# A change to a kernel

A Trainium2 kernel in raw Bass for eight cores. Each change is traced through the code before it is run; then its result is given, and at the end why.

## The inputs

From the reference program:

~~~python
kernel_name = 'mk_seq_postln_d1_jaxref_4096_76ff36'
def setup_inputs(seed: int = 0):
    np.random.seed(seed)
    _w = jnp.asarray
    def _L0_attn_setup():
        import jax, jax.numpy as jnp
        import numpy as np
        HIDDEN = 4096
        N_HEADS = 32
        N_KV_HEADS = 8
        HEAD_DIM = HIDDEN // N_HEADS
        N_REP = N_HEADS // N_KV_HEADS
        KV_DIM = N_KV_HEADS * HEAD_DIM
        def _kaiming_uniform(key, out_f, in_f):
            bound = 1.0 / np.sqrt(in_f)
            return jax.random.uniform(key, (out_f, in_f), jnp.float32, -bound, bound)
        def bitnet_linear(x, weight, scale_param):
            s = jnp.maximum(jnp.mean(jnp.abs(weight), axis=1), 1e-08)
            binary_w = jnp.sign(weight / s[:, None])
            y = jnp.einsum('bsi,oi->bso', x, binary_w)
            y = y * (s * scale_param)[None, None, :]
            return jnp.nan_to_num(y, nan=0.0, posinf=1000000.0, neginf=-1000000.0)
        key = jax.random.key(seed)
        ks = jax.random.split(key, 5)
        return {'hidden_states': jax.random.normal(ks[0], (1, 2048, HIDDEN), jnp.float32), 'q_weight': _kaiming_uniform(ks[1], HIDDEN, HIDDEN), 'q_scale': jnp.ones((HIDDEN,), jnp.float32), 'k_weight': _kaiming_uniform(ks[2], KV_DIM, HIDDEN), 'k_scale': jnp.ones((KV_DIM,), jnp.float32), 'v_weight': _kaiming_uniform(ks[3], KV_DIM, HIDDEN), 'v_scale': jnp.ones((KV_DIM,), jnp.float32), 'o_weight': _kaiming_uniform(ks[4], HIDDEN, HIDDEN), 'o_scale': jnp.ones((HIDDEN,), jnp.float32)}
    _L0_attn_in = _L0_attn_setup()
    def _L0_ffn_setup():
        import jax, jax.numpy as jnp
        import numpy as np
        B, S, D_IN, D_OUT = (2, 2048, 4096, 4096)
        E, K, R = (8, 2, 16)
        SCALING = 32.0 / 16.0
        key = jax.random.key(seed)
        ks = jax.random.split(key, 6)
        x = jax.random.normal(ks[0], (B, S, D_IN), dtype=jnp.float32)
        gate_w = jax.random.normal(ks[1], (E, D_IN), dtype=jnp.float32) * 0.02
        base_w = jax.random.normal(ks[2], (D_OUT, D_IN), dtype=jnp.float32) * 0.02
        base_b = jax.random.normal(ks[3], (D_OUT,), dtype=jnp.float32) * 0.02
        lora_A = jax.random.normal(ks[4], (E, R, D_IN), dtype=jnp.float32) * 0.02
        lora_B = jax.random.normal(ks[5], (E, D_OUT, R), dtype=jnp.float32) * 0.02
        return {'x': x, 'gate_w': gate_w, 'base_w': base_w, 'base_b': base_b, 'lora_A': lora_A, 'lora_B': lora_B}
    _L0_ffn_in = _L0_ffn_setup()
    _d = {
        "L0_attn_hidden_states": _L0_attn_in["hidden_states"],
        "L0_attn_q_weight": _L0_attn_in["q_weight"],
        "L0_attn_q_scale": _L0_attn_in["q_scale"],
        "L0_attn_k_weight": _L0_attn_in["k_weight"],
        "L0_attn_k_scale": _L0_attn_in["k_scale"],
        "L0_attn_v_weight": _L0_attn_in["v_weight"],
        "L0_attn_v_scale": _L0_attn_in["v_scale"],
        "L0_attn_o_weight": _L0_attn_in["o_weight"],
        "L0_attn_o_scale": _L0_attn_in["o_scale"],
        "L0_ffn_gate_w": _L0_ffn_in["gate_w"],
        "L0_ffn_base_w": _L0_ffn_in["base_w"],
        "L0_ffn_base_b": _L0_ffn_in["base_b"],
        "L0_ffn_lora_A": _L0_ffn_in["lora_A"],
        "L0_ffn_lora_B": _L0_ffn_in["lora_B"],
    }
    _x0 = _d["L0_attn_hidden_states"]
    _d["L0_attn_hidden_states"] = jax.random.normal(jax.random.fold_in(jax.random.key(seed), 1), (4, 4096, 4096), dtype=_x0.dtype)
    del _x0
    return _d
~~~

## The kernel

This version passes the check below. Parts that the changes do not touch are left out, as marked.

~~~python
import numpy as np
import ml_dtypes
from contextlib import ExitStack
import concourse.bass as bass
import concourse.mybir as mybir
from concourse.bass_utils import run_bass_kernel_spmd
F32 = mybir.dt.float32
BF16 = mybir.dt.bfloat16
AF = mybir.ActivationFunctionType
ALU = mybir.AluOpType
AX = mybir.AxisListType
BF = ml_dtypes.bfloat16
D = 4096
S = 4096
T = 2048
H = 32
HK = 8
HD = 128
NQT = 4
NP = 16
NG = 8
RSQ = float(1.0 / np.sqrt(HD))
NQF = float(-0.5 * np.sqrt(HD))
NKF = float(-0.5 / np.sqrt(HD))
GROUPS = [4, 5, 6, 7, 1, 2, 3, 0]
class Ctx:
    pass
def sem(c, name):
    return c.st.enter_context(c.nc.semaphore(name))
def sems(c, name, n):
    return [sem(c, f"{name}{j}") for j in range(n)]
def dma_no(n, ring):
    return 16 * (n // ring + 1)
def declare(c):
    nc, st = c.nc, c.st
    def inp(name, shape, dt=F32):
        return nc.dram_tensor(name, shape, dt, kind="ExternalInput")
    def scr(name, shape, dt=BF16):
        return nc.dram_tensor(name, shape, dt, kind="Internal")
# ... lines 40 to 52 left out
    c.y = nc.dram_tensor("y", [NQT, 32, 128, 512], F32, kind="ExternalOutput")
# ... lines 54 to 63 left out
    c.A = st.enter_context(nc.sbuf_tensor("A", [128, 106400], BF16))
    a = c.A.ap()
    af = a.bitcast(F32)
    def b16(off, n):
        return a[:, off // 2:off // 2 + n]
    def f32(off, n):
        return af[:, off // 4:off // 4 + n]
# ... lines 71 to 101 left out
    c.PS = st.enter_context(nc.psum_tensor("PS", [128, 4096], F32))
    ps = c.PS.ap()
    c.bank = [ps[:, 512 * j:512 * j + 512] for j in range(8)]
    c.ps = ps
class KV:
    W_EACH = 20
# ... lines 108 to 147 left out
    def pieces(self, gi):
        a = 64 + self.W_EACH * (gi - 1)
        all_ = list(range(a, min(a + self.W_EACH, 64 + 136))) if gi else []
        return all_[:5], all_[5:13], all_[13:]
    def tiles(self, gi):
        return [t for t in range(5 * (gi - 1), min(5 * gi, 32))] if gi else []
    def misc(self, gi, what, j=0):
        order = {0: ["sk"] + [("n", a) for a in range(8)] + ["sv"]}
        n = 0
        for g in range(NG):
            seq = order.get(g) or ((["sq"] if g >= 2 else []) + [("n", a) for a in range(8)])
            if g == gi:
                return n + seq.index((what, j) if what == "n" else what)
            n += len(seq)
        return n
    def square(self, kc):
        return self.wqb[kc - 4][:, 0:512] if kc in (4, 5) else self.ksq[kc % 4]
def kv_sp(c, kv, sy):
# ... lines 166 to 168 left out
    def load_x(gi, dc):
        n = gi * 32 + dc
        if n >= 3:
            sy.wait_ge(kv.xc, n - 2)
        sy.dma_start(kv.xst[n % 3], c.x.ap()[GROUPS[gi], dc, :, :]).then_inc(kv.xl[n % 3], 16)
# ... lines 174 to 196 left out
    for gi in range(NG):
# ... lines 198 to 200 left out
        for dp in range(16):
            if gi + 1 < NG:
                load_x(gi + 1, 2 * dp)
                load_x(gi + 1, 2 * dp + 1)
            if dp % 2 and dp // 2 < len(t):
                load_w(t[dp // 2])
def kv_act(c, kv, s):
    def cast_x(gi, dc):
        n = gi * 32 + dc
        s.wait_ge(kv.xl[n % 3], dma_no(n, 3))
        if gi >= 1:
            if dc // 2 < 15:
                s.wait_ge(kv.xf, 15 * (gi - 1) + dc // 2 + 1)
            else:
                s.wait_ge(kv.out, 16 * gi)
            if dc == 0 and GROUPS[gi - 1] in (1, 2, 3):
                s.wait_ge(kv.xs, 64 * GROUPS[gi - 1])
        s.activation(c.XG[:, dc, :], kv.xst[n % 3], AF.Copy).then_inc(kv.xc, 1)
# ... lines 219 to 239 left out
    def square_k(gi, ko):
        kc = 8 * gi + ko
        s.wait_ge(kv.kd, kc + 1)
        if kc >= 6:
            g4, k4 = (kc - 4) // 8, (kc - 4) % 8
            s.wait_ge(kv.mm, kv.misc(g4, "n", k4) + 1)
        s.activation(kv.square(kc), kv.kev[kc % 3], AF.Square).then_inc(kv.ka, 1)
    def evac_v(gi, vi):
        n = 16 * gi + 8 + vi
        s.wait_ge(kv.out, n + 1)
        pv = 2 * gi + vi // 4
        if pv:
            s.wait_ge(kv.vs, 16 * pv)
        hf, ts = vi % 2, (vi // 2) % 2
        s.activation(kv.vev[:, 4 * hf:4 * hf + 4, ts, :],
                     c.bank[n % 6].rearrange("p (a b) -> p a b", a=4), AF.Copy).then_inc(kv.va, 1)
    s.wait_ge(kv.cst, 80)
    s.activation(c.gtb, kv.gtf, AF.Copy).then_inc(kv.gtc, 1)
# ... lines 258 to 278 left out
    for gi in range(1, NG):
# ... lines 280 to 284 left out
        for k in range(4, 12):
            if k - 4 < len(b):
                take_w(b[k - 4])
            if k < 8:
# ... lines 289 to 291 left out
        for dp in range(16):
            if gi + 1 < NG:
                cast_x(gi + 1, 2 * dp)
                cast_x(gi + 1, 2 * dp + 1)
            if dp % 2 and dp // 2 < len(t):
                take_w(t[dp // 2])
        evac_v(gi, 5)
        evac_v(gi, 7)
def kv_pe(c, kv, t):
    def bank_free(n):
        m = n - 6
        if m < 0:
            return
        gi, k = m // 16, m % 16
        if k < 8:
            t.wait_ge(kv.kd, 8 * gi + k + 1)
        elif k % 2 == 0:
            t.wait_ge(kv.vd, 4 * gi + (k - 8) // 2 + 1)
        else:
            t.wait_ge(kv.va, 4 * gi + (k - 8) // 2 + 1)
    def mm(gi, k, dc):
        b = c.bank[(16 * gi + k) % 6]
        if k < 8:
            return t.matmul(b, kv.WK[:, dc, k * 128:k * 128 + 128], c.XG[:, dc, :],
                            start=(dc == 0), stop=(dc == 31))
        ts, hf = (k - 8) // 2, k % 2
        return t.matmul(b, c.XG[:, dc, ts * 128:ts * 128 + 128],
                        kv.WV[:, dc, hf * 512:hf * 512 + 512], start=(dc == 0), stop=(dc == 31))
    def misc_bank(m):
        if m >= 2:
            t.wait_ge(kv.mr, m - 1)
        return c.bank[6 + m % 2]
    def norm(gi, ko):
        kc = 8 * gi + ko
        t.wait_ge(kv.ka, kc + 1)
        b = misc_bank(kv.misc(gi, "n", ko))
        t.matmul(b, c.onesb, kv.square(kc), start=True, stop=True).then_inc(kv.mm, 1)
    def scale_kv(acc, m):
        b = misc_bank(m)
        for k in range(8):
            last = t.matmul(b[:, k:k + 1], acc[:, k * 128:k * 128 + 128], c.onesf[:, 0:1],
                            start=True, stop=True)
        last.then_inc(kv.mm, 1)
    def scale_q(gi, m):
        b = misc_bank(m)
        ts = kv.tiles(gi)
        t.wait_ge(kv.aq, ts[-1] + 1)
        for j, tl in enumerate(ts):
            last = t.matmul(b[:, j:j + 1], kv.absq[tl % 8], c.onesf[:, 0:1], start=True, stop=True)
        last.then_inc(kv.mm, 1)
# ... lines 342 to 367 left out
    def scale_v():
        t.wait_ge(kv.wabs, 64)
        scale_kv(kv.accv, kv.misc(0, "sv"))
# ... lines 371 to 380 left out
                scale_q(gi - 1, kv.misc(gi, "sq"))
            norm(gi, k - 4)
        by_dc(gi, [12, 13, 14, 15], free_x=True)
    scale_q(NG - 1, kv.misc(NG, ""))
def kv_dve(c, kv, v):
    parts = [0]
    steps = [0]
    def step(i):
        steps[0] += 1
        i.then_inc(kv.scl, 1)
    def sums(n):
        v.wait_ge(kv.wl[n % 3], dma_no(n, 3))
        src = kv.wst[n % 3].rearrange("p (o j) -> p o j", j=2)
        acc = (kv.acck if n < 32 else kv.accv)[:, (n % 2) * 512:(n % 2) * 512 + 512]
        if n % 32 < 2:
            v.tensor_reduce(acc, src, AX.X, ALU.add,
                            apply_absolute_value=True).then_inc(kv.wabs, 1)
            return
        v.wait_ge(kv.wabs, n)
        parts[0] += 1
        v.tensor_reduce(kv.tmp, src, AX.X, ALU.add, apply_absolute_value=True).then_inc(kv.tab, 1)
        v.wait_ge(kv.tab, parts[0])
        v.tensor_tensor(acc, acc, kv.tmp, ALU.add).then_inc(kv.wabs, 1)
    def piece(n):
        m = n - 64
        if m >= 128:
            return
        tl, q = m // 4, m % 4
        if q == 0:
            v.wait_ge(kv.wabs, n)
            if tl:
                v.wait_ge(kv.aq, tl)
        v.wait_ge(kv.wl[n % 3], dma_no(n, 3))
        v.tensor_reduce(kv.absp[:, :, q], kv.wst[n % 3].rearrange("p (d o j) -> p o d j", d=4, j=2),
                        AX.XY, ALU.add, apply_absolute_value=True).then_inc(kv.wabs, 1)
        if q == 3:
            v.wait_ge(kv.wabs, n + 1)
            if tl >= 8:
                v.wait_ge(kv.mm, kv.misc((tl - 8) // 5 + 2, "sq") + 1)
            v.tensor_reduce(kv.absq[tl % 8], kv.absp, AX.X, ALU.add).then_inc(kv.aq, 1)
    def evac_k(gi, ko):
        n, kc = 16 * gi + ko, 8 * gi + ko
        v.wait_ge(kv.out, n + 1)
        if kc >= 3:
            v.wait_ge(kv.ks[kc % 3], dma_no(kc - 3, 3))
            v.wait_ge(kv.ka, kc - 2)
        v.tensor_scalar(kv.kev[kc % 3], c.bank[n % 6], c.sk[:, ko:ko + 1], None,
                        ALU.mult).then_inc(kv.kd, 1)
    def evac_v(gi, vi):
        n = 16 * gi + 8 + vi
        v.wait_ge(kv.out, n + 1)
        pv = 2 * gi + vi // 4
        if pv:
            v.wait_ge(kv.vs, 16 * pv)
        v.tensor_copy(kv.vev[:, 0:4, (vi // 2) % 2, :],
                      c.bank[n % 6].rearrange("p (a b) -> p a b", a=4)).then_inc(kv.vd, 1)
    def norm_max(gi, ko):
        m = kv.misc(gi, "n", ko)
        v.wait_ge(kv.mm, m + 1)
        v.tensor_reduce(c.KM[:, ko * 8 + gi:ko * 8 + gi + 1], c.bank[6 + m % 2], AX.X,
                        ALU.max).then_inc(kv.mr, 1)
    def scale_kv(m, col, out):
        v.wait_ge(kv.mm, m + 1)
        v.tensor_scalar(c.tmp8, c.bank[6 + m % 2][:, 0:8], 1.0 / 4096.0, 1e-8, ALU.mult,
                        ALU.max).then_inc(kv.mr, 1)
        v.wait_ge(kv.mr, m + 1)
        step(v.tensor_tensor(out, c.tmp8, col, ALU.mult))
        v.wait_ge(kv.scl, steps[0])
    def scale_q(gi, m):
        ts = kv.tiles(gi)
        n = len(ts)
        v.wait_ge(kv.mm, m + 1)
        v.tensor_scalar(c.tmp8[:, 0:n], c.bank[6 + m % 2][:, 0:n], 1.0 / 4096.0, 1e-8, ALU.mult,
                        ALU.max).then_inc(kv.mr, 1)
        v.wait_ge(kv.mr, m + 1)
        step(v.scalar_tensor_tensor(c.sq[:, ts[0]:ts[0] + n], c.tmp8[:, 0:n], RSQ,
                                    c.qsc[:, ts[0]:ts[0] + n], ALU.mult, ALU.mult))
        v.wait_ge(kv.scl, steps[0])
    v.wait_ge(kv.cst, 80)
    v.wait_ge(kv.gtc, 1)
    for n in range(32):
        sums(n)
    scale_kv(kv.misc(0, "sk"), c.ksc, c.sk)
    for ko in range(6):
        evac_k(0, ko)
    sums(32)
    sums(33)
    for d2 in range(1, 16):
        sums(32 + 2 * d2)
        sums(33 + 2 * d2)
        if d2 >= 6 and d2 % 2 == 0:
            norm_max(0, d2 // 2 - 3)
    norm_max(0, 5)
    evac_k(0, 6)
    evac_k(0, 7)
    evac_v(0, 0)
    evac_v(0, 2)
    norm_max(0, 6)
    norm_max(0, 7)
    scale_kv(kv.misc(0, "sv"), c.vsc, c.sv)
    evac_v(0, 4)
    evac_v(0, 6)
    for gi in range(1, NG):
        a, b, t = kv.pieces(gi)
        for n in a:
            piece(n)
        for ko in range(4):
            evac_k(gi, ko)
        for k in range(4, 12):
            if k - 4 < len(b):
                piece(b[k - 4])
            if k < 8:
                evac_k(gi, k)
            elif k % 2 == 0:
                evac_v(gi, k - 8)
            if k == 4 and gi >= 2:
                scale_q(gi - 1, kv.misc(gi, "sq"))
            norm_max(gi, k - 4)
        for n in t:
            piece(n)
        evac_v(gi, 4)
        evac_v(gi, 6)
    scale_q(NG - 1, kv.misc(NG, ""))
    v.wait_ge(kv.mr, kv.misc(NG, "") + 1)
    v.tensor_reduce(c.tmp8, c.KM.rearrange("p (a b) -> p a b", a=8), AX.X,
                    ALU.max).then_inc(kv.nk, 1)
    v.wait_ge(kv.nk, 1)
    v.tensor_scalar(c.nk, c.tmp8, NKF, None, ALU.mult).then_inc(kv.nk, 1)
def kv_pool(c, kv, g):
    def store_w(n):
        m = n - 64
        g.wait_ge(kv.ws, n + 1)
        src = kv.wqb[m % 2]
        if m < 128:
            dst = c.WQS.ap()[m // 4, :, (m % 4) * 1024:(m % 4) * 1024 + 1024]
        elif m < 132:
            dst = c.LAS.ap()[:, (m - 128) * 1024:(m - 128) * 1024 + 1024]
        else:
            dst = c.LBS.ap()[:, (m - 132) * 1024:(m - 132) * 1024 + 1024]
        g.dma_start(dst, src).then_inc(kv.wst_done[m % 2], 16)
    def store_k(gi, ko):
        kc, gr = 8 * gi + ko, GROUPS[gi]
        g.wait_ge(kv.kd, kc + 1)
        g.dma_start(c.KS.ap()[ko, gr // 2, :, (gr % 2) * 512:(gr % 2) * 512 + 512],
                    kv.kev[kc % 3]).then_inc(kv.ks[kc % 3], 16)
    def store_v(gi, half):
        gr = GROUPS[gi]
        g.wait_ge(kv.vd, 4 * gi + 2 * half + 2)
        g.wait_ge(kv.va, 4 * gi + 2 * half + 2)
        c8 = (gr % 2) * 4 + half * 2
        g.dma_start(c.VS.ap()[:, gr // 2, :, c8 * 128:c8 * 128 + 256].rearrange("h p d -> p h d"),
                    kv.vev.rearrange("p h t d -> p h (t d)")).then_inc(kv.vs, 16)
    def store_x(gi):
        for j in range(4):
            g.wait_ge(kv.xc, 32 * gi + 8 * j + 8)
            g.dma_start(c.XB.ap()[GROUPS[gi] - 1, :, j * 4096:j * 4096 + 4096],
                        c.XG[:, 8 * j:8 * j + 8, :].rearrange("p a b -> p (a b)")
                        ).then_inc(kv.xs, 16)
    for ko in range(8):
        store_k(0, ko)
    store_v(0, 0)
    store_v(0, 1)
    for gi in range(1, NG):
        a, b, t = kv.pieces(gi)
        if GROUPS[gi] in (1, 2, 3):
            store_x(gi)
        for n in a:
            store_w(n)
        for ko in range(4):
            store_k(gi, ko)
        for k in range(4, 12):
            if k - 4 < len(b):
                store_w(b[k - 4])
            if k < 8:
                store_k(gi, k)
        store_v(gi, 0)
        for n in t:
            store_w(n)
        store_v(gi, 1)
    for kc in range(61, 64):
        g.wait_ge(kv.ks[kc % 3], dma_no(kc, 3))
    g.wait_ge(kv.vs, 16 * 2 * NG)
    for m in (134, 135):
        g.wait_ge(kv.wst_done[m % 2], dma_no(m, 2))
    g.wait_ge(kv.xs, 64 * 3)
class Fill:
    def __init__(self, kind, qt, x, n):
        self.kind, self.qt, self.x, self.n = kind, qt, x, n
class Plan:
    LEN = {"Q": 32, "N": 1, "D": 2, "SO": 1, "O": 32, "S1": 1, "S2": 1, "G": 32, "L": 32, "T": 4,
           "F": 33}
    TAKEN = {"Q": "qa", "N": "nr", "D": "dl", "SO": "so", "O": "rt", "F": "rt", "S1": "s1",
             "G": "gl", "L": "lw", "T": "lo"}
    def __init__(self):
        self.fills = []
        self.toks = []
        self.later = []
        self.now = 0
        self.n_ln = 0
        self.bank, self.before, self.recent = [], [], [None, None]
        self.open = None
        self.order()
        self.weights()
        self.count()
    def fill(self, kind, qt, x):
        f = len(self.fills)
        self.fills.append(Fill(kind, qt, x, self.LEN[kind]))
        bank = 1 - self.bank[f - 1 if self.open is None else self.open] if f else 0
        self.bank.append(bank)
        self.before.append(self.recent[bank])
        self.recent[bank] = f
        return f
    def mm(self, f, a, b):
        self.toks.append(("M", f, a, b))
        if b < self.fills[f].n:
            self.open = f
            return
        if self.open == f:
            self.open = None
        kind = self.fills[f].kind
        if kind in ("O", "F"):
            self.due(2, ("SQ", f))
            self.due(4, ("AC", f))
        elif kind == "D":
            self.due(2, ("AO", self.fills[f].x))
        elif kind == "G":
            self.due(1, ("GE", f))
            self.due(2, ("GX", f))
    def whole(self, kind, qt, x):
        f = self.fill(kind, qt, x)
        self.mm(f, 0, self.fills[f].n)
    def due(self, steps, tok):
        self.later.append((self.now + steps, tok))
    def step(self, n=1):
        for _ in range(n):
            self.now += 1
            ready = [x for x in self.later if x[0] <= self.now]
            self.later = [x for x in self.later if x[0] > self.now]
            for _, tok in ready:
                self.toks.append(tok)
    def ln(self, which, qt, do):
        self.toks.append(("LN", self.n_ln, which, qt, do))
        if which == 0:
            self.due(1, ("XB", self.n_ln, qt, do))
        self.n_ln += 1
    def side(self, q, u):
        fills, stats, rows = [], [], []
        if q == 0:
            return fills, stats, rows
        a = 15 if q == 1 else 13
        b = 19
        p = q - 1
        if u < a:
            for do in range(32 * u // a, 32 * (u + 1) // a):
                if q == 1:
                    fills.append(("SO", p, do))
                fills.append(("O", p, do))
        if u >= b:
            if u == b:
                fills += [("G", p, 0), ("L", p, 0)]
            n = 32 - b
            for do in range(32 * (u - b) // n, 32 * (u - b + 1) // n):
                fills.append(("F", p, do))
        if u == a or (u == 0 and q >= 2):
            k = (p, 0) if u else (p - 1, 1)
            stats = [("S1", *k), ("S2", *k)]
        if a <= u < b:
            at = [32 * (j - 10) // (16 * (b - a) - 10) for j in range(16 * (u - a), 16 * (u - a) + 17)]
            rows = [(0, p, range(max(at[j], 0), max(at[j + 1], 0))) for j in range(16)]
        elif q >= 2 and 1 <= u < a:
            at = [32 * j // (16 * (a - 1)) for j in range(16 * (u - 1), 16 * (u - 1) + 17)]
            rows = [(1, p - 1, range(at[j], at[j + 1])) for j in range(16)]
        return fills, stats, rows
    def order(self):
        self.whole("Q", 0, 0)
        self.whole("N", 0, 0)
        self.toks.append(("S", 0))
        last = 32 * NQT
        for i in range(last):
            q, u = i // 32, i % 32
            fills, stats, rows = self.side(q, u)
            todo = [(k, a, b) for k, a, b in fills]
            first, end = 0, 16
            if i + 1 < last:
                at = 0
                if u == 31:
                    at = len(todo) // 2
                todo.insert(at, ("Q", (i + 1) // 32, i + 1))
            total = sum(self.LEN[k] for k, _, _ in todo)
            if total <= 40:
                first, end = (5, 13) if u == 31 else (0, 13)
            done, at, cur, pos = 0, 0, None, 0
            n_step = None
            for p in range(NP):
                g = 16 * i + p
                if g + 1 < 16 * last:
                    self.toks.append(("S", g + 1))
                if i and p == 3:
                    self.whole("D", (i - 1) // 32, i - 1)
                if n_step == p:
                    self.whole("N", (i + 1) // 32, i + 1)
                if stats and p == 6:
                    for kind, qt, x in stats:
                        self.whole(kind, qt, x)
                quota = total if p >= end - 1 else max(0, total * (p - first + 1) // (end - first))
                while done < quota:
                    if cur is None:
                        kind, qt, x = todo[at]
                        at += 1
                        cur, pos = self.fill(kind, qt, x), 0
                    n = min(self.fills[cur].n - pos, quota - done)
                    self.mm(cur, pos, pos + n)
                    pos += n
                    done += n
                    if pos == self.fills[cur].n:
                        if self.fills[cur].kind == "Q":
                            n_step = min(p + 2, 15)
                        elif self.fills[cur].kind == "G":
                            self.due(4, ("T+", self.fills[cur].qt))
                        cur = None
                self.toks.append(("V", g))
                if rows:
                    which, qt, dos = rows[p]
                    for do in dos:
                        self.ln(which, qt, do)
                self.step()
                self.gate_turn()
        self.tail()
    def gate_turn(self):
        for j in range(len(self.toks) - 1, -1, -1):
            if self.toks[j][0] == "T+":
                qt = self.toks.pop(j)[1]
                self.whole("T", qt, 0)
                return
            if self.toks[j][0] in ("S", "M"):
                return
    def unit(self, kind, qt, x):
        f = self.fill(kind, qt, x)
        n = self.fills[f].n
        for a in range(0, n, 8):
            b = n if a + 16 > n else a + 8
            self.mm(f, a, b)
            self.step()
            if b == n:
                return
    def tail(self):
        self.step(3)
        self.whole("D", 3, 127)
        self.step(6)
        for do in range(32):
            if do == 1:
                self.whole("S1", 2, 1)
                self.whole("S2", 2, 1)
            if do >= 4:
                for j in range(32 * (do - 4) // 28, 32 * (do - 3) // 28):
                    self.ln(1, 2, j)
            self.unit("O", 3, do)
        self.step(6)
        self.whole("S1", 3, 0)
        self.whole("S2", 3, 0)
        for do in range(32):
            self.ln(0, 3, do)
            self.step()
        self.step(2)
        self.whole("G", 3, 0)
        self.unit("L", 3, 0)
        self.step(6)
        self.whole("T", 3, 0)
        for do in range(32):
            self.unit("F", 3, do)
        self.step(6)
        self.whole("S1", 3, 1)
        self.whole("S2", 3, 1)
        for do in range(32):
            self.ln(1, 3, do)
            self.step()
    def weights(self):
        self.wt = []
        self.wno = {}
        for f, x in enumerate(self.fills):
            if x.kind in ("Q", "O", "F", "L"):
                self.wno[f] = len(self.wt)
                self.wt.append(f)
        self.made = [self.fills[f].kind in ("O", "F") and self.fills[f].qt == 0 for f in self.wt]
        toks = []
        for tok in self.toks:
            toks.append(tok)
            if tok[0] == "M" and tok[1] in self.wno:
                nxt = self.wno[tok[1]] + 2
                n = self.fills[tok[1]].n
                if nxt < len(self.wt) and self.made[nxt]:
                    for j in range(-(-4 * tok[2] // n), -(-4 * tok[3] // n)):
                        toks.append(("WP", nxt, j))
        self.toks = toks
    def count(self):
        self.comp, self.taken, self.unitno = {}, {}, {}
        self.at = {}
        n = dict.fromkeys(["qa", "nr", "dl", "so", "rt", "s1", "s2", "gl", "lw", "lo"], 0)
        self.find = {}
        for j, tok in enumerate(self.toks):
            if tok[0] == "M":
                x = self.fills[tok[1]]
                if tok[3] < x.n:
                    continue
                f = tok[1]
                self.comp[f] = len(self.comp) + 1
                self.at["M", f] = j
                self.find[x.kind, x.qt, x.x] = f
                if x.kind == "S2":
                    n["s2"] += 1
                    self.taken[f] = ("st", 3 * n["s2"] - 1)
                else:
                    s = self.TAKEN[x.kind]
                    n[s] += 1
                    self.taken[f] = (s, n[s])
                    if x.kind in ("O", "F"):
                        self.unitno[f] = n[s] - 1
            elif tok[0] in ("S", "V", "LN"):
                self.at[tok[0], tok[1]] = j
            elif tok[0] == "WP":
                self.at["WP", tok[1], tok[2]] = j
        self.units = sorted(self.unitno, key=lambda f: self.unitno[f])
        self.lnno = {(t[2], t[3], t[4]): t[1] for t in self.toks if t[0] == "LN"}
        self.loads, self.stores, self.pieces = [0], [0], []
        self.loadno, self.storeno, self.pieceno = {}, {}, {}
        nl, ns, npc, nlo = [0] * 3, [0] * 3, 0, 0
        self.nsums = {}
        self.lorano = {}
        no = 0
        for w in range(len(self.wt)):
            s = w % 3
            if self.made[w]:
                self.pieceno[w] = npc
                npc += 4
                ns[s] += 1
                if self.fills[self.wt[w]].kind == "O":
                    self.nsums[w] = no
                    no += 4
                else:
                    self.lorano[w] = nlo
                    nlo += 1
            else:
                nl[s] += 1
            self.loadno[w], self.storeno[w] = nl[s], ns[s]
    def done(self, kind, qt, x):
        return self.comp[self.find[kind, qt, x]]
    def stat_no(self, which, qt):
        return (self.taken[self.find["S2", qt, which]][1] + 1) // 3
    def stats_before(self, u):
        x = self.fills[self.units[u - 1]]
        return self.done("S2", x.qt, "OF".index(x.kind))
    def bf16_before(self, n):
        return sum(1 for (which, _, _), m in self.lnno.items() if which == 0 and m < n)
class Tok:
    def __init__(self, c):
        w, r = c.WR, c.RS
        self.K = c.b16(w, 4096)
        self.V = c.b16(w + 8192, 4096)
        self.W = [c.b16(w + 16384 + 8448 * j, 4224).rearrange("p (a b) -> p a b", a=33)
                  for j in range(3)]
        w2 = w + 41728
        self.res = [c.f32(w2 + 2048 * j, 512) for j in range(3)]
        self.rt = [c.f32(w2 + 6144 + 2048 * j, 512) for j in range(2)]
        self.sq = c.f32(w2 + 10240, 512)
        self.acc1 = c.f32(w2 + 12288, 512)
        self.acc2 = c.f32(w2 + 14336, 512)
        self.mean = c.f32(w2 + 16384, 512)
        self.rstd = c.f32(w2 + 18432, 512)
        self.loww = c.b16(w2 + 20480, 512)
        self.absp = c.f32(w2 + 21504, 512).rearrange("p (o q) -> p o q", q=4)
        assert w2 + 21504 + 2048 <= w + 65536
        self.AO = [c.b16(w + 65536 + 32768 * j, 16384).rearrange("p (a b) -> p a b", a=32)
                   for j in range(2)]
        self.pt = [c.b16(r + 2048 * j, 1024) for j in range(4)]
        self.acc = [c.f32(r + 8192 + 4096 * j, 1024) for j in range(2)]
        self.accb = [c.b16(r + 16384 + 1024 * j, 512) for j in range(2)]
        self.qt = [c.b16(r + 18432 + 1024 * j, 512) for j in range(2)]
        self.qsq = c.b16(r + 20480, 512)
        self.rec = c.f32(r + 21504, 512)
        self.rin = [c.f32(r + 23552 + 2048 * j, 512) for j in range(2)]
        self.x1r = [c.f32(r + 27648 + 2048 * j, 512) for j in range(2)]
        self.wf = [c.f32(r + 31744 + 4096 * j, 1024) for j in range(2)]
        self.low = c.f32(r + 39936, 512)
        self.absq = [c.f32(r + 41984 + 512 * j, 128) for j in range(2)]
        assert r + 41984 + 1024 <= r + 44032
        self.fu = sem(c, "fill_done")
        self.qk = sem(c, "scores")
        self.ex = sem(c, "exp")
        self.pv = sem(c, "pv")
        self.ac = sem(c, "den_partial")
        self.dl = sem(c, "den_log")
        self.rc = sem(c, "den_recip")
        self.ao = sem(c, "att_out")
        self.q = sem(c, "q_scaled")
        self.qa = sem(c, "q_squared")
        self.nr = sem(c, "q_norm_max")
        self.ng = sem(c, "guard")
        self.so = sem(c, "wo_mean")
        self.so2 = sem(c, "wo_scale")
        self.rt_ = sem(c, "residual_row")
        self.sqd = sem(c, "row_squared")
        self.a2 = sem(c, "row_summed")
        self.s1 = sem(c, "mean")
        self.st = sem(c, "var_step")
        self.rl = sem(c, "var_log")
        self.rs = sem(c, "rstd")
        self.l1 = sem(c, "ln_centred")
        self.ln = sem(c, "ln_row")
        self.xb = sem(c, "x1_bf16")
        self.gl = sem(c, "gate_logits")
        self.gstep = sem(c, "gate_step")
        self.ge = sem(c, "gate_exp")
        self.lw = sem(c, "lora_low")
        self.lo = sem(c, "lora_weighted")
        self.wa = sem(c, "w_piece")
# ... lines 896 to 910 left out
def part_no(g):
    i, p = g // 16, g % 16
    return 16 * i + (1 if p < 2 else 2 if p < 4 else p - 1)
def tk_loads(pl):
    out = []
    at = pl.at
    for w, f in enumerate(pl.wt):
        free = at["M", pl.wt[w - 3]] if w >= 3 else -1
        if pl.made[w]:
            for j in range(4):
                n = pl.pieceno[w] + j
                out.append((-1 if n < 2 else n, "WF", w, j))
            if pl.fills[f].kind == "F":
                out.append((free, "WL", w, 0))
        else:
            out.append((free, "W", w, 0))
    order = [(w, j) for t in pl.toks if t[0] == "WP" for w, j in [t[1:3]]]
    out = [(at["WP", *order[k - 2]] if o == "WF" and k >= 2 else k, o, w, j) for k, o, w, j in out]
    for n in range(128):
        i, blk = (n // 4) * 4, n % 4
        g = 16 * (i - 1) + 4 * blk + 3
        out.append((at["S", g] if i else -1, "K", n, 0))
        out.append((at["V", g] if i else -1, "V", n, 0))
    for qt in range(1, NQT):
        for j in range(4):
            out.append((at["M", pl.find["Q", qt - 1, 32 * qt - 1]], "X", qt, j))
    for v, f in enumerate(pl.units):
        free = at["M", pl.units[v - 3]] if v >= 3 else -1
        if pl.fills[f].kind == "F":
            free = max(free, at["LN", pl.lnno[0, pl.fills[f].qt, pl.fills[f].x]])
        out.append((free, "R", v, 0))
    for (which, qt, do), n in pl.lnno.items():
        free = at["M", pl.find["OF"[which], qt, do]]
        if n >= 2:
            free = max(free, at["LN", n - 2])
        out.append((free, "L", n, (which, qt, do)))
    return sorted(out, key=lambda x: x[0])
def tk_sp(c, tk, pl, sy):
    def slot_free(w):
        if w >= 3:
            sy.wait_ge(tk.fu, pl.comp[pl.wt[w - 3]])
            if pl.made[w - 3]:
                sy.wait_ge(tk.ws[w % 3], 16 * pl.storeno[w - 3])
# ... lines 954 to 1020 left out
def tk_pe(c, tk, pl, t):
    def weight_ready(f):
        w = pl.wno[f]
        if pl.made[w]:
            t.wait_ge(tk.wa, pl.pieceno[w] + 4)
            if pl.fills[f].kind == "F":
                t.wait_ge(tk.ll, 16 * (pl.lorano[w] + 1))
        else:
            t.wait_ge(tk.wl[w % 3], 16 * pl.loadno[w])
        return tk.W[w % 3]
    def fill(f, a, b):
        x = pl.fills[f]
        k, out = x.kind, c.bank[6 + pl.bank[f]]
        if a == 0 and pl.before[f] is not None:
            name, val = pl.taken[pl.before[f]]
            t.wait_ge(tk.by[name], val)
        AO = tk.AO[x.qt % 2]
        if k in ("Q", "O", "F", "L"):
            W = tk.W[pl.wno[f] % 3]
            if a == 0:
                weight_ready(f)
                if k == "O":
                    t.wait_ge(tk.ao, 32 * x.qt + 32)
                elif k != "Q":
                    t.wait_ge(tk.xb, 32 * x.qt + 32)
            for j in range(a, b):
                if k == "Q" and x.qt and j % 8 == 0:
                    t.wait_ge(tk.xl[j // 8], 16 * x.qt)
                if j == 32:
                    t.wait_ge(tk.lo, x.qt + 1)
                rhs = c.XG[:, j, :] if k == "Q" else tk.loww if j == 32 else AO[:, j, :]
                last = t.matmul(out, W[:, j, :], rhs, start=(j == 0), stop=(j == x.n - 1))
        elif k == "N":
            t.wait_ge(tk.qa, x.x + 1)
            last = t.matmul(out, c.onesb, tk.qsq, start=True, stop=True)
        elif k == "D":
            t.wait_ge(tk.ac, 16 * x.x + 16)
            t.matmul(out, c.onesb, tk.accb[0], start=True, stop=False)
            last = t.matmul(out, c.onesb, tk.accb[1], start=False, stop=True)
        elif k == "SO":
            t.wait_ge(tk.wq, x.x + 1)
            last = t.matmul(out[:, 0:1], tk.absq[x.x % 2], c.onesf[:, 0:1], start=True, stop=True)
        elif k in ("S1", "S2"):
            v = pl.unitno[pl.find["OF"[x.x], x.qt, 31]]
            t.wait_ge(tk.a2, v + 1)
            last = t.matmul(out, c.onesf, tk.acc1 if k == "S1" else tk.acc2, start=True, stop=True)
        elif k == "G":
            t.wait_ge(tk.xb, 32 * x.qt + 32)
            for j in range(4 * a, 4 * b):
                m, dc = j // 32, j % 32
                last = t.matmul(out[:, 8 * m:8 * m + 8], AO[:, dc, 128 * m:128 * m + 128],
                                c.gtb[:, 8 * dc:8 * dc + 8], start=(dc == 0), stop=(dc == 31))
        elif k == "T":
            t.wait_ge(tk.gstep, 8 * (x.qt + 1))
            for m in range(4):
                last = t.transpose(out.bitcast(BF16)[:, 128 * m:128 * m + 128],
                                   c.w8x[:, 128 * m:128 * m + 128], c.idb)
        if b == x.n:
            last.then_inc(tk.fu, 1)
    for tok in pl.toks:
        if tok[0] == "M":
            fill(*tok[1:4])
        elif tok[0] == "S":
# ... lines 1084 to 1091 left out
            for j in range(2):
                cc = 2 * p + j
                last = t.matmul(c.bank[2 * (g % 2) + j], tk.K[:, cc * 128:cc * 128 + 128],
                                tk.qt[i % 2], start=True, stop=True)
            last.then_inc(tk.qk, 1)
        elif tok[0] == "V":
# ... lines 1098 to 1104 left out
            for j in range(2):
                cc = 2 * p + j
                last = t.matmul(c.bank[4 + i % 2], tk.V[:, cc * 128:cc * 128 + 128],
                                tk.pt[g % 4][:, 512 * j:512 * j + 512],
                                start=(cc == 0), stop=(cc == 31))
            last.then_inc(tk.pv, 1)
def tk_act(c, tk, pl, s):
    def took(f):
        s.wait_ge(tk.fu, pl.comp[f])
        return c.bank[6 + pl.bank[f]]
    for tok in pl.toks:
        if tok[0] == "S":
# ... lines 1117 to 1186 left out
def tk_dve(c, tk, pl, v):
# ... lines 1188 to 1190 left out
    def took(f):
        v.wait_ge(tk.fu, pl.comp[f])
        return c.bank[6 + pl.bank[f]]
    def add_up(g):
        i, p = g // 16, g % 16
# ... lines 1196 to 1213 left out
    for tok in pl.toks:
        if tok[0] == "V":
            add_up(tok[1])
        elif tok[0] == "AO":
# ... lines 1218 to 1221 left out
            if qt >= 2 and h == 0:
                v.wait_ge(tk.fu, pl.done("F", qt - 2, 31))
            v.scalar_tensor_tensor(tk.AO[qt % 2][:, h, :], c.bank[4 + i % 2],
                                   c.sv[:, h // 4:h // 4 + 1], tk.rec, ALU.mult,
                                   ALU.mult).then_inc(tk.ao, 1)
        elif tok[0] == "M" and tok[3] == pl.fills[tok[1]].n:
            f = tok[1]
            x = pl.fills[f]
            if x.kind == "N":
# ... lines 1231 to 1239 left out
                v.scalar_tensor_tensor(c.negu[:, i % 2:i % 2 + 1], c.nm, NQF,
                                       c.nk[:, kvh:kvh + 1], ALU.mult,
                                       ALU.add).then_inc(tk.ng, 1)
            elif x.kind == "SO":
                b = took(f)
                if x.x:
# ... lines 1246 to 1267 left out
            elif x.kind == "S1":
                b = took(f)
                if n_ln[0]:
                    v.wait_ge(tk.ln, n_ln[0])
                v.tensor_scalar(tk.mean, b, 1.0 / 4096.0, None, ALU.mult).then_inc(tk.s1, 1)
                v.wait_ge(tk.s1, n_st[0] + 1)
                v.tensor_tensor(tk.rstd, tk.mean, tk.mean, ALU.mult).then_inc(tk.st, 1)
# ... lines 1275 to 1355 left out
        elif tok[0] == "WP":
# ... lines 1357 to 1367 left out
            if j == 3:
                v.wait_ge(tk.wd, m + 1)
                if do >= 2:
                    v.wait_ge(tk.fu, pl.done("SO", 0, do - 2))
                v.tensor_reduce(tk.absq[do % 2], tk.absp, AX.X, ALU.add).then_inc(tk.wq, 1)
def tk_pool(c, tk, pl, g):
# ... lines 1374 to 1401 left out
    for j in range(3):
        g.wait_ge(tk.ws[j], 16 * max(pl.storeno[w] for w in range(len(pl.wt)) if w % 3 == j))
def build_program():
    nc = bass.Bass("TRN2", target_bir_lowering=False)
# ... lines 1406 to 1413 left out
            def _(e):
                kv_sp(c, kv, e)
            @blk.scalar
            def _(e):
                kv_act(c, kv, e)
            @blk.tensor
            def _(e):
                kv_pe(c, kv, e)
            @blk.vector
            def _(e):
                kv_dve(c, kv, e)
            @blk.gpsimd
            def _(e):
                kv_pool(c, kv, e)
# ... lines 1428 to 1431 left out
            def _(e):
                tk_sp(c, tk, pl, e)
            @blk.scalar
            def _(e):
                tk_act(c, tk, pl, e)
            @blk.tensor
            def _(e):
                tk_pe(c, tk, pl, e)
            @blk.vector
            def _(e):
                tk_dve(c, tk, pl, e)
            @blk.gpsimd
            def _(e):
                tk_pool(c, tk, pl, e)
    nc.finalize()
    return nc
def bit_rows(w):
    w = np.asarray(w, np.float32).reshape(32, 128, 4, 4, 2, 128)
    return np.ascontiguousarray(w.transpose(0, 2, 5, 3, 1, 4)).reshape(32, 4, 128, 1024)
def kv_rows(w):
    w = np.asarray(w, np.float32).reshape(2, 512, 16, 2, 128)
    return np.ascontiguousarray(w.transpose(2, 0, 4, 1, 3)).reshape(16, 2, 128, 1024)
def kernel(L0_attn_hidden_states, L0_attn_q_weight, L0_attn_q_scale,
# ... lines 1455 to 1476 left out
    for core in range(8):
        xs = np.roll(hs[core // 2], -T * (core % 2), axis=0)
        xt = np.ascontiguousarray(xs.reshape(NG, 512, 32, 128).transpose(0, 2, 3, 1))
        in_maps.append(dict(shared, x=xt))
    nc = build_program()
    res = run_bass_kernel_spmd(nc, in_maps, core_ids=list(range(8)))
# ... lines 1483 to 1489 left out
~~~

## The check

Each version is built for the chip and then run in the instruction-level simulator with its race detector on. The run must end, and the outputs must be finite and agree with the reference within bounds. A version can fail by a data race, a semaphore race, a deadlock, NaN or inf, wrong values, a read of memory that it has not written, or a refusal by the build. The simulator fills memory that was never written with NaN and refuses most reads of bytes that still belong to an earlier tile. The race detector takes semaphore waits and drains, with what follows from them, as order. Queue order serves between TensorE's matmuls and transposes, except in the row-tile case below; on another engine it does not order a compute instruction's write after an earlier compute instruction's read, whatever the distance. It also counts as data races, when nothing orders them, two engines on one PSUM bank and 32-partition quadrant, reads included; two matmuls from different row tiles of one tiling mode into one bank and quadrant; and two Pool instructions in which different Q7 cores both read or both write the same 16 partitions, the cores being counted from each operand's start partition. A wait on an engine's compute instruction covers its earlier compute instructions. Most reads of SBUF or PSUM bytes last written under another tensor's name are refused, padding included.

## Change 1, to the kernel above

~~~diff
--- before.py
+++ after.py
@@ -578,14 +578,14 @@
         self.now = 0
         self.n_ln = 0
         self.bank, self.before, self.recent = [], [], [None, None]
-        self.open = None
+        self.open, self.closed = None, 0
         self.order()
         self.weights()
         self.count()
     def fill(self, kind, qt, x):
         f = len(self.fills)
         self.fills.append(Fill(kind, qt, x, self.LEN[kind]))
-        bank = 1 - self.bank[f - 1 if self.open is None else self.open] if f else 0
+        bank = 1 - (self.closed if self.open is None else self.bank[self.open])
         self.bank.append(bank)
         self.before.append(self.recent[bank])
         self.recent[bank] = f
@@ -595,8 +595,8 @@
         if b < self.fills[f].n:
             self.open = f
             return
-        if self.open == f:
-            self.open = None
+        if self.open in (f, None):
+            self.open, self.closed = None, self.bank[f]
         kind = self.fills[f].kind
         if kind in ("O", "F"):
             self.due(2, ("SQ", f))
@@ -632,8 +632,6 @@
         p = q - 1
         if u < a:
             for do in range(32 * u // a, 32 * (u + 1) // a):
-                if q == 1:
-                    fills.append(("SO", p, do))
                 fills.append(("O", p, do))
         if u >= b:
             if u == b:
@@ -675,6 +673,8 @@
                 g = 16 * i + p
                 if g + 1 < 16 * last:
                     self.toks.append(("S", g + 1))
+                if i == 32 and p == 2:
+                    self.whole("SO", 0, 0)
                 if i and p == 3:
                     self.whole("D", (i - 1) // 32, i - 1)
                 if n_step == p:
@@ -692,6 +692,9 @@
                     self.mm(cur, pos, pos + n)
                     pos += n
                     done += n
+                    x = self.fills[cur]
+                    if x.kind == "O" and q == 1 and x.x < 31 and pos - n < 16 <= pos < x.n:
+                        self.whole("SO", x.qt, x.x + 1)
                     if pos == self.fills[cur].n:
                         if self.fills[cur].kind == "Q":
                             n_step = min(p + 2, 15)
~~~

### Trace

**Step 1. The diff, hunk by hunk.**
- Hunk 1, `Plan.__init__`: adds `self.closed = 0` beside `self.open`.
- Hunk 1, `fill`: the PSUM bank (6 or 7) of a new fill is now the opposite of the open fill's bank, or of `self.closed` when none is open. Before, it was the opposite of the last allocated fill.
- Hunk 2, `mm`: a completing fill sets `closed` to its own bank when it was the open one or none was open.
- Hunk 3, `side`: the `("SO", p, do)` entries leave the q = 1 list, so `total` falls by one per O.
- Hunk 4, `order`: `SO(0,0)` is issued whole at i = 32, p = 2.
- Hunk 5, `order`: `SO(do+1)` is issued whole inside the O fill of `do`, when its position first reaches 16. This touches `fu`, `wq`, `so`, `absq` and banks 6 and 7.

**Step 2. Bank choice.** The first fill has `closed = 0`, so it takes 1 where it took 0 before; `recent` starts empty for both, so only the labels swap. For an O open in bank b, an inserted SO takes 1 - b. On completing the SO, `self.open in (f, None)` is false because the O is open, so the O stays open. A D or N inserted next also takes 1 - b, and its `before` is the SO, whose release is `("so", n)`. When the O completes, `closed = b`, so the next fill takes 1 - b. Could an inserted fill land in the open fill's bank? No: `self.bank[self.open]` is always the value negated, and a partial `mm` sets `open` before any `whole` can follow it. This closes.

**Step 3. Is every SO still issued?** At q = 1 and u < 15, `32*u//15` gives two O's per i, or three at u = 7 and u = 14. With the Q fill, `total` is 96 or 128, `first` is 0 and `end` is 16, so quota grows by 6 or 8 per p. A chunk is at most 8 long, so no O can jump from below 16 to 32 in one `mm`. The test `pos - n < 16 <= pos < x.n` fires exactly once per O. That gives SO(1) to SO(31), and hunk 4 gives SO(0). `find["SO", 0, do]` exists for all 32. This closes.

**Step 4. Are the sums ready at SO(0) and SO(1)?** PE waits `t.wait_ge(tk.wq, x.x + 1)`. DVE makes each `wq` increment in the `("WP", nxt, 3)` token. `weights` places these after the `M` tokens of the weight two places earlier: `nxt = self.wno[tok[1]] + 2`.

The weight order near i = 32 is Q32 (issued in i = 31), then Q33, O0, O1 (i = 32), then Q34, O2, O3 (i = 33). O0's pieces therefore ride on Q32 and are all placed before i = 32. SO(0) at i = 32, p = 2 comes after them.

O1's pieces ride on Q33, which ends at p = 5. O0 then runs 4 (p = 5), 10 (p = 6), 16 (p = 7), and SO(1) is placed at p = 7. The second `wq` increment is earlier in token order than SO(1). Both cases close.

**Step 5. SO(2).** O2's weight number is O1's plus 2, since only Q34 lies between. Its `made` entry is true, because it is kind O with qt 0. So O2's pieces ride on O1 itself.

O1's positions at i = 32: Q33 and O0 use 64 of the quota, and p = 10 ends at 66, so O1 reaches 2 at p = 10, 8 at p = 11, 14 at p = 12, 20 at p = 13, 26 at p = 14 and 32 at p = 15. The piece range is `range(-(-4 * tok[2] // n), -(-4 * tok[3] // n))` with n = 32:
- 0 to 2: range(0, 1), piece 0.
- 2 to 8: range(1, 1), none.
- 8 to 14: range(1, 2), piece 1.
- 14 to 20: range(2, 3), piece 2.
- 20 to 26: range(3, 4), piece 3.

SO(2) is inserted right after the chunk 14 to 20, as 14 < 16 <= 20 < 32. The token order is M(O1,14,20), WP(O2,2), M(SO2,0,1), and only at p = 14 M(O1,20,26), WP(O2,3).

**Step 6. Can both engines get past that order?** PE, at the SO(2) token, waits `tk.wq` >= 3. The third increment is the `tensor_reduce(tk.absq[do % 2], ...).then_inc(tk.wq, 1)` under `if j == 3` for do = 2, that is DVE's WP(O2,3).

DVE walks the same `pl.toks` in order. At M(SO2,0,1) the test `tok[3] == pl.fills[tok[1]].n` holds (1 == 1), and the branch `elif x.kind == "SO":` begins with `b = took(f)`, which is `v.wait_ge(tk.fu, pl.comp[f])`. The value `comp[SO2]` counts SO2's own completion in PE order, and PE increments `fu` for it only after its matmul.

So PE waits for a DVE increment that stands after DVE's wait for PE. Neither can be reached on any schedule, because each engine issues its own stream in order.

**Step 7. Could `wq` reach 3 by another route?** The one printed increment is at j == 3, once per weight. F weights of qt 0 come only from u >= 19, far later, so they cannot help. Lines 1357 to 1367, before the j == 3 branch, are left out. They cannot supply an early third count without making `wait_ge(tk.wq, x.x + 1)` no guard for `absq[x.x % 2]`. The DVE lines after `took(f)` in the SO branch are left out too, but the wait precedes them. The question closes with the cycle standing.

**Step 8. What was the order before the change?** SO(2) followed Q34 in `todo` at i = 33, after O1 had ended and WP(O2,3) was placed. This agrees with that version passing, so the count of step 5 stands. In the new order the same pattern would recur for each O whose successor is separated from it by one Q, such as SO(4) inside O3.

**Step 9. Remaining places.** The `absq[do % 2]` reuse is guarded by `v.wait_ge(tk.fu, pl.done("SO", 0, do - 2))`; for do = 2 that is SO(0), already complete. SO operands, shapes and engines are unchanged, so nothing new arises for the build's operand rules. The Trainium skill's PSUM page asks for bank-level guarding, and step 2 keeps SO out of the open O's bank, with `before` guarding the earlier occupant.

**Step 10. Weighing.** The only fault found is the wait cycle at SO(2) in i = 32, p = 13. It is certain on every schedule and met before any output is complete. The forecast is that PE stops on `wq` >= 3 while DVE stops on `fu`, and the run does not end.

Verdict before the run: it deadlocks (chance of passing: 3 in 100).

### Result

The version deadlocked.

~~~text
DeadlockException: Deadlock detected!
simulate(): machine quiescent with 5 timeline(s) still parked — deadlock:
  Core 0: PE waits for DVE, DVE waits for PE.
  Core 0: PE is stuck at I-28786 (EventSemaphore, just before kernel.py:1065): w_abs_tile (Sem161) is 2 and must be >= 3. DVE I-54440 (TensorReduce, kernel.py:1375) would add 1, but comes 16 instructions after I-54424, where DVE is stuck; 29 more instructions would add to it.
  Core 0: DVE is stuck at I-54424 (EventSemaphore, just before kernel.py:1250): fill_done (Sem130) is 103 and must be >= 104. PE I-28787 (Matmult, kernel.py:1065) would add 1, but comes 1 instruction after I-28786, where PE is stuck; 596 more instructions would add to it.
  Core 0: SP is stuck at I-9488 (EventSemaphore, just before kernel.py:982): w_piece (Sem159) is 11 and must be >= 12. ACT I-15235 (Activation, kernel.py:1187) would add 1, but comes 5 instructions after I-15230, where ACT is stuck; 244 more instructions would add to it.
  Core 0: ACT is stuck at I-15230 (EventSemaphore, just before kernel.py:1128): scores (Sem131) is 527 and must be >= 528. PE I-28793 (Matmult, kernel.py:1097) would add 1, but comes 7 instructions after I-28786, where PE is stuck; 1520 more instructions would add to it.
  Core 0: PL is stuck at I-64836 (EventSemaphore, just before kernel.py:1400): w_piece (Sem159) is 11 and must be >= 12. ACT I-15235 (Activation, kernel.py:1187) would add 1, but comes 5 instructions after I-15230, where ACT is stuck; 244 more instructions would add to it.
~~~

## Trying a fix

Steps 5 and 6 found this fault: PE waits for w_abs_tile >= 3 with 2 counted, ahead of SO(2)'s matmul, while DVE waits for fill_done >= 104 sixteen instructions before its TensorReduce. SO must follow piece 3, which `WP` places only once the O passes position 24.

~~~diff
--- before.py
+++ after.py
@@ -694,5 +694,5 @@
                     done += n
                     x = self.fills[cur]
-                    if x.kind == "O" and q == 1 and x.x < 31 and pos - n < 16 <= pos < x.n:
+                    if x.kind == "O" and q == 1 and x.x < 31 and pos - n < 25 <= pos:
                         self.whole("SO", x.qt, x.x + 1)
                     if pos == self.fills[cur].n:
~~~

The chunk that first reaches 25 carries piece 3, and its `WP` token lands before SO. At totals of 128 the chunk runs 24 to 32, so the bound `pos < x.n` must go; SO then follows the closed O in the other bank. Each O still fires once, and `absq` reuse stays ordered. The remaining risk is the left-out scale code of DVE, which likely keeps one column per SO. Chance of passing: 86 in 100.

The patched version passed the check.

The run confirms that waiting for the chunk that reaches 25 clears the deadlock; the patched version was not run on a chip. The patch cures the fault. At totals of 128, SO(15), SO(16), SO(17), SO(30) and SO(31) follow a closed O, so that nesting is given up. "Each O still fires once" is false of O31, which `x.x < 31` excludes. The remark on scale code guessed at left-out lines. No hunk was tested alone.

## Why change 1 failed

The rule is the code's: when two in-order streams walk one token list, and the stream that makes an input also waits for the token that needs it, the making must stand before that wait. Before the change, each SO stood in `todo` as a fill of its own, after the previous O had ended and its last piece token was placed. The debugging page of the Trainium skill counts unsatisfiable semaphore waits among hang causes, so a chip would hang too (not run).

The trace in hindsight. The forecast was right, by the right cause. Steps 5 and 6 decided it, and both hold. One sentence is false, in step 1: before the change a new fill did not always take the opposite of the last allocated fill's bank, since `f - 1 if self.open is None else self.open` already took the opposite of the open fill's bank when one was open. Only the choice with none open changed, and no later step rests on that sentence.

Step 7 leaned on left-out DVE lines for there being no other route to a third `wq` count. The message settles it: the count stood at 2, and the increment it names comes after DVE's wait. Step 8's claim that the order recurs, as for SO(4) inside O3, was not run in the failing version, since the machine stopped at SO(2). The patched version passed with all 32 SO fills issued.

To carry over. When a change moves a fill earlier in a token list that several engines walk in order, find the token that makes its input. If the engine that makes it also waits, directly or through another engine, for the fill, check that this token still precedes the fill, above all where the making is spread over another fill's steps.
